# A change to a kernel

A Trainium2 kernel in raw Bass. Each change is traced through the code before it is run; then its result is given, and at the end why.

## The inputs

The reference program's inputs, by name, type and shape:

~~~text
x: float32 [8, 112, 256]
ctx_1024: float32 [8, 375, 256]
g_xattn: float32 [2]
g_ffn: float32 [2]
L0_xattn_Wq: float32 [256, 256]
L0_xattn_Wkv: float32 [256, 512]
L0_xattn_Wp: float32 [256, 256]
L0_xattn_bp: float32 [256]
L0_xattn_ln_g: float32 [16]
L0_xattn_ln_b: float32 [16]
L0_ffn_weight: float32 [256, 256]
L0_ffn_aux_weight1: float32 [256, 256]
L0_ffn_aux_weight2: float32 [256, 256]
L0_ffn_bias: float32 [256]
L1_xattn_Wq1: float32 [256, 512]
L1_xattn_Wk1: float32 [256, 512]
L1_xattn_Wv1: float32 [256, 512]
L1_xattn_Wk2: float32 [256, 512]
L1_xattn_Wv2: float32 [256, 512]
L1_xattn_Wo: float32 [512, 256]
L1_xattn_bo: float32 [256]
L1_ffn_gate_w: float32 [8, 256]
L1_ffn_gate_up_proj: float32 [8, 2048, 256]
L1_ffn_down_proj: float32 [8, 256, 1024]
~~~

## The kernel

This version passes the check below. Parts that the changes do not touch are left out, as marked.

~~~python
import itertools
import numpy as np
import concourse.bass as bass
from concourse import mybir
from contextlib import ExitStack
F = mybir.dt.float32
FR = mybir.dt.float32r
I32 = mybir.dt.int32
U32 = mybir.dt.uint32
ALU = mybir.AluOpType
ACT = mybir.ActivationFunctionType
AX = mybir.AxisListType
NB, NQ, NC, D = 8, 112, 375, 256
H0, H1 = 16, 8
NT = NB * NQ
NE, NI = 8, 1024
KT1 = [(0, 112), (112, 125), (237, 125), (362, 125)]
EPS = 1e-5
NO_ROW = 4096
ROW = D + 2
class Order:
    def __init__(self):
        self.entries, self.ordinal, self.total = [], {}, {}
    def put(self, stage, *i):
        self.total[stage] = self.total.get(stage, 0) + 1
        self.ordinal[(stage, *i)] = self.total[stage]
        self.entries.append((stage, *i))
    def n(self, stage, *i):
        return self.ordinal[(stage, *i)]
class Engine:
    def __init__(self, eng):
        self.eng, self.met = eng, [{}]
    def wait_ge(self, sem, value):
        if self.met[-1].get(sem.name, 0) < value:
            self.eng.wait_ge(sem, value)
            self.met[-1][sem.name] = value
def matmul3(e, out, a, b, start, stop):
    (ah, al), (bh, bl) = a, b
    e.matmul(out, ah, bh, start=start, stop=False)
    e.matmul(out, ah, bl, start=False, stop=False)
    return e.matmul(out, al, bh, start=False, stop=stop)
def f_(ap):
    return ap.bitcast(F)
NPAIR = NB * H1 // 2
LAST_A = 2 * NB - 1
SPLIT_FROM = 2
PAIRED = [(n, f) for n in range(NB, 2 * NB) for f in range(H1 // 2)]
NQUAD = NB * H0 // 4
BANK_USERS = ("xt", "kp", "v", "spk", "spq", "qt2", "ff0", "ff1", "ff2", "k1", "q1", "v1", "obT", "awT", "wo", "f2",
              "rt0", "rt4", "rb")
def emptied_by(stage, *i):
    other = {"rb": "rbc", "obT": "aw", "awT": "aT", "rt0": "rt1", "rt4": "rt5"}
    if stage in ("wo", "f2"):
        return "res", i[0] % NB, 2 if stage == "f2" else 1 if i[0] < NB else 3
    if stage in ("kp", "v"):
        return {"kp": "kq", "v": "vc"}[stage], i[0], i[1]
    return (other.get(stage, stage + "c"), *i)
QUAD = ((-0.75, "S0"), (0.52, "max0"), (3.51, "qt2"), (3.89, "qt2c"), (7.55, "st"), (8.59, "ex"), (10.69, "V0"))
FIRST = ((-30, "stats0", 0), (-29.76, "rs0", 0), (-29, "wq"), (-24.69, "norm", 0, 0), (-25, "gain"),
# ... lines 60 to 69 left out
PREP = ((-37.87, "cs"), (-35.37, "norm", 0), (-32.44, "kp", 1, 0), (-32.74, "xt", 0), (-30.56, "xtc", 0),
# ... lines 71 to 74 left out
VALUES = ((-14.52, "v", 1, 0), (-13.63, "vc", 1), (-0.32, "v", 0, 0), (2.34, "v", 0, 1), (6.34, "vc", 0))
# ... lines 76 to 79 left out
PAIR = ((0.31, "S"), (3.2, "sc"), (9.69, "T"), (13.33, "V"))
PAIR_LAST = ((-1.33, "S"), (4.41, "T"), (9.45, "V"))
# ... lines 82 to 92 left out
TAIL_LAST = ((1.58, "rv"), (4.84, "rb"), (6.92, "rbc"), (8.1, "aT"), (9.72, "wo"), (10.67, "res", 3),
             (12.58, "stats", 3), (13.49, "norm", 3), (14.22, "xt", 3), (14.48, "xtc", 3), (18.76, "rt0"),
             (18.07, "rt1"), (18.88, "rt2"), (19.96, "rt3"), (22.21, "rt4"), (24.61, "rt5"))
SPLIT = ((4.0, 0), (4.72, 1), (6.9, 2), (15.65, 3), (15.74, 4), (22.13, 5))
WARM = {("kp", 0, 1, 0): 36, ("spk", 0, 0): 26, ("spk", 0, 2): 24, ("xt", NB - 1, 3): 18, ("rt4", NB - 1): 26, ("xin", 0): 56}
def attention_order():
    order, timed = Order(), []
    TQ, TP, TL = 5.5, 6.4, 4.4
    T1 = TQ * NQUAD + 4
    def at(time, *entry):
        timed.append((time, len(timed), entry))
# ... lines 104 to 137 left out
def expert_order():
# ... lines 139 to 146 left out
    for c in range(3):
        put("load", 2, c)
    put("xin", 0)
    units = [(x, dc) for x in range(NE) for dc in range(4)]
    for i in range(len(units) + 2):
        if i < len(units):
# ... lines 153 to 156 left out
            if dc == 2 and x + 1 < NE:
                put("xin", x + 1)
                if x + 2 < NE:
                    put("pair", x + 2)
# ... lines 161 to 183 left out
def build(nc, A, out):
    ctx = ExitStack()
    with ctx:
        def sb(name, shape, dt=F):
            return ctx.enter_context(nc.sbuf_tensor(name, shape, dt))
        sems = {}
        def s(name):
            if name not in sems:
                sems[name] = ctx.enter_context(nc.semaphore("s_" + name))
            return sems[name]
        def overlay(size, *groups):
            made = {}
            for group in groups:
                with ExitStack() as own:
                    for name, n, dt in group:
                        made[name] = own.enter_context(nc.sbuf_tensor(name, [128, n], dt))
            sb(groups[0][0][0] + "_all", [128, size])
            return made
        ps = ctx.enter_context(nc.psum_tensor("ps", [128, 8, 512], F))
        ident = sb("ident", [128, 128])
        X = sb("X", [NQ, NB, D])
        XN = sb("XN", [NQ, NB, ROW])
# ... lines 206 to 213 left out
        B = overlay(30720,
# ... lines 215 to 224 left out
        def tile(name, *shape):
            a = B[name][0:shape[0], :]
            if len(shape) == 3:
                a = a.rearrange("p (a b) -> p a b", a=shape[1])
            if len(shape) == 4:
                a = a.rearrange("p (a b c) -> p a b c", a=shape[1], b=shape[2])
            return a
        CT, ZT = tile("CT", 128, 2, 3000), tile("ZT", 128, 4 * ROW)
        KT = [tile(f"KT{i}", 128, 4, 376) for i in range(2)]
        QA, QB = ([tile(f"{n}{i}", 128, 448) for i in range(2)] for n in ("QA", "QB"))
        KN = [tile(f"KN{i}", 125, 4, 512) for i in range(2)]
        kraw = tile("kraw", 125, 2, 512)
        V0 = [tile(f"V0{i}", 125, 3, 512) for i in range(2)]
        KK = [tile(f"KK{i}", 128, 8, 488) for i in range(2)]
        QL = [tile(f"QL{i}", 128, 2, 4, NQ) for i in range(2)]
        VV = [tile(f"VV{i}", 125, 4, 512) for i in range(2)]
        W1 = {n: tile(n, 128, 2, 512) for n in w1n}
        WO = tile("WO", 128, 4, 256)
        WR, WL = [B[f"WR{i}"] for i in range(3)], [B[f"WL{i}"] for i in range(3)]
        WH = [B[f"WH{i}"] for i in range(2)]
        WS, XGf = overlay(3584, [("WS", 3584, F)], [("XGf", 3584, FR)]).values()
        XTf, XTo = overlay(1792, [("XT", 1792, F)], [("XTo", 1536, FR)]).values()
        XT = XTf[:, :].rearrange("p (a b) -> p a b", a=2)
        def cols(o, a, b):
            return WS[:, o:o + a * b].rearrange("p (a b) -> p a b", a=a)
        Wq0, Wkv, Wp = cols(0, 2, 256), cols(512, 2, 512), cols(1536, 2, 256)
        FW = [cols(2048 + 512 * i, 2, 256) for i in range(3)]
        GW = sb("GW", [128, 2, NE])
        bias = sb("bias", [NQ, 3, D])
        PF = sb("P", [128, 5120])
        P = PF[0:NQ, 0:2048].rearrange("p (a b) -> p a b", a=4)
        PT = PF[:, 2048:4736].rearrange("p (a b) -> p a b", a=6)
        PQ = PF[0:125, 1088:5120].rearrange("p (a b) -> p a b", a=3)
# ... lines 258 to 268 left out
        FT, FC = (S2[:, o:o + 512].rearrange("p (a b) -> p a b", a=2) for o in (2048, 2560))
        tt = sb("tt", [NQ, 2, D])
        G, Bt = (S2[0:NQ, i * 256:(i + 1) * 256] for i in range(2))
        CS = [tile(f"CS{i}", 128, 2, 2, 376) for i in range(2)]
# ... lines 273 to 275 left out
        R = {n: sb("r_" + n, [NQ, NB, NE]) for n in ("p", "e1", "o1", "e2", "o2", "p2", "m", "t", "u")}
# ... lines 277 to 284 left out
        tri, ones = sq[0:NQ, 0, 0:NQ], sq[0:NQ, 1, 0:NQ]
        XN2s = [(t[0:NQ, 0:k * ROW].rearrange("p (a b) -> p a b", a=k), k) for t, k in
                ((B["XN2a"], 5), (B["XN2b"], 1), (S2[:, 3072:4096], 2))]
        XN2 = [t[:, i, :] for t, k in XN2s for i in range(k)]
        EX = sb("EX", [128, NE, 3, 2])
        rows_i = sb("rows_i", [128, NE, 3], I32)
        xs = nc.dram_tensor("xs", [NE * NT, ROW], F).ap()
        result = out.rearrange("b q d -> (b q) d")
        def weight(x, t_):
            return EX[:, x, t_, 0:1]
        def result_rows(x, t_):
            return bass.IndirectOffsetOnAxis(ap=rows_i[:, x, t_:t_ + 1], axis=0)
        def scatter_add(e, rows, src):
            return e.indirect_dma_start(result, rows, src, None, bounds_check=NT - 1, oob_is_err=False, compute_op=ALU.add)
        PTf = PF[:, 1536:5120]
        HS = PTf[:, 0:1024]
        SG, H32 = (PTf[:, o:o + 1024].rearrange("p (a b) -> p a b", a=2) for o in (1024, 2048))
        HT = HTf[:, 0:3072].rearrange("p (j v n) -> p j v n", j=3, v=2)
        HTo = (HTf[:, 3072:4096], XTo[:, 0:1024])
        XGT = XGf[:, 0:2048].rearrange("p (j v n) -> p j v n", j=2, v=2)
        XGTo = XTo[:, 1024:1536].rearrange("p (v n) -> p v n", v=2)
        YSo = PTf[:, 3072:3328]
        YS = cols(2048, 4, 256)
        XG = PF[:, 0:1280].rearrange("p (a b) -> p a b", a=5)
# ... lines 309 to 318 left out
        def bank(*entry):
            return 5 + bank_use[entry][0]
        def bank_sem(*entry):
            return s(f"bank{bank_use[entry][0]}")
        def emptied(*entries):
            values = {}
            for entry in entries:
                k, n = bank_use[entry]
                values[k] = max(values.get(k, 0), n)
            return [(s(f"bank{k}"), v) for k, v in values.items()]
        PAIRS = [(0, 1), (2, 3), (4, 7)]
        pair_use = {}
        for entry in moe.entries:
            if entry[0] in ("xin", "up"):
                pair_use[entry] = len(pair_use)
        def pair_done(*entry):
            u = pair_use[entry]
            return s(f"pair{u % 3}"), u // 3 + 1
        def pair(n, f):
            return (n - NB) * (H1 // 2) + f
        def scores_of(n):
            return pair(n, H1 // 2)
        def first_layer_left(w, b):
            w.wait_ge(s("st"), 4 * (NB - 1 + b))
            w.wait_ge(s("av0"), 4 * (NB - 1 + b))
        def split_done(x, c):
            return s("wl"), 6 * x + c + 1
        ONES_SET, PS_SET, ZT_SET, KV_SET, Q_SET, G_SET = 2, 6, 6, 12, 18, 20
        ID_SET, MH_SET, V0_SET, KN1_SET, PAD_SET = 2, 3, 8, 10, 12
        def heads(tile_):
            return tile_.rearrange("p (h d) -> p h d", d=32)
        def keep_warm(e, w, *entry):
            w.wait_ge(s("pool0"), ID_SET)
            for _ in range(WARM.get(entry, 0)):
                e.transpose(ps[:, 0, 0:128], ident[:, :], ident[:, :])
        def context0(e, to, b, j, cs):
            off = j * 125
            for k in range(2):
                if b < SPLIT_FROM:
                    t = e.matmul(to, CT[:, k, b * NC + off:b * NC + off + 125], Wkv[:, k, cs], start=(k == 0),
                                 stop=(k == 1))
                else:
                    t = matmul3(e, to, [CS[b % 2][:, v, k, off:off + 125] for v in range(2)],
                                [W_[:, k, cs] for W_ in Wkvs], k == 0, k == 1)
            return t
        def tensor_attention(e, w):
            def take(*entry):
                k, n = bank_use[entry]
                if n > 1:
                    w.wait_ge(s(f"bank{k}"), n - 1)
                return 5 + k
            for stage, *i in order.entries:
# ... lines 371 to 427 left out
                elif stage == "S0":
                    q, = i
                    b, k = divmod(q, 4)
                    if q >= 2:
                        w.wait_ge(s("ex"), q - 1)
                    if k == 0:
                        for sem_, v in emptied(*(("spk", b, j) for j in range(3)), ("spq", b)):
# ... lines 435 to 460 left out
                elif stage == "V0":
                    q, = i
                    b, k = divmod(q, 4)
                    w.wait_ge(s("ex"), q + 1)
                    if k == 0:
                        if b:
# ... lines 467 to 547 left out
                elif stage == "S":
# ... lines 549 to 551 left out
                    if p == 0:
                        w.wait_ge(s("smax"), NQUAD)
                        w.wait_ge(s("ex"), NQUAD)
                    else:
                        w.wait_ge(s("prob"), 2 * p)
# ... lines 557 to 664 left out
                    t = e.matmul(ps[0:NQ, bk, 8:16], ones[:, :], R["m"][:, b, :], start=True, stop=True)
                    t.then_inc(s("rt4"), 1)
        def tensor_experts(e, w):
            w.wait_ge(s("prob"), 2 * NPAIR)
            w.wait_ge(s("pt_act"), NPAIR)
            w.wait_ge(s("pt_dve"), NPAIR)
            w.wait_ge(s("aT1"), NB)
            for sem_, v in emptied(*bank_use):
                w.wait_ge(sem_, v)
            count = []
            for stage, *i in moe.entries:
                keep_warm(e, w, stage, *i)
                if stage == "xin":
                    x, = i
                    u, j = pair_use[(stage, x)], x % 2
                    bk = PAIRS[u % 3][0]
                    if u >= 3:
                        w.wait_ge(s(f"pair{u % 3}"), u // 3)
                    for t_ in range(2):
                        w.wait_ge(s(f"xg{2 * j + t_}"), 32 * (x // 2 + 1))
                        for k in range(2):
                            t = e.transpose(ps[:, bk, k * 256 + t_ * 128:k * 256 + t_ * 128 + 128],
                                            XG[:, 2 * j + t_, k * 128:(k + 1) * 128], ident[:, :])
                    t.then_inc(s("xin"), 1)
                elif stage == "up":
                    x, dc = i
                    if dc == 2:
                        count.append(count_of(e, w, x))
                    u, j = pair_use[(stage, x, dc)], x % 2
                    if u >= 3:
                        w.wait_ge(s(f"pair{u % 3}"), u // 3)
                    w.wait_ge(*pair_done("xin", x))
                    for part in range(2):
                        for c2 in range(2):
                            for k in range(2):
                                o = k * 2048 + part * 1024 + (2 * dc + c2) * 128
                                w.wait_ge(*split_done(x, o // 1024))
                                t = matmul3(e, ps[:, PAIRS[u % 3][part], c2 * 256:(c2 + 1) * 256],
                                            [WH[x % 2][:, o:o + 128], WL[x % 3][:, o:o + 128]],
                                            [XGT[:, j, v, k * 256:(k + 1) * 256] for v in range(2)], k == 0, k == 1)
                        t.then_inc(s("gate" if part == 0 else "up"), 1)
                elif stage == "down":
                    x, dc = i
                    u = 4 * x + dc
                    w.wait_ge(s("hid"), u + 1)
                    w.wait_ge(*split_done(x, 4 + dc // 2))
                    for t_ in range(2):
                        if dc == 0 and x > 0:
                            w.wait_ge(s(f"yc{t_}"), x)
                        for c2 in range(2):
                            o, wo = c2 * 256 + t_ * 128, 4096 + (2 * dc + c2) * 256
                            t = matmul3(e, ps[:, 5 + t_, 0:256], [HT[:, u % 3, v, o:o + 128] for v in range(2)],
                                        [WH[x % 2][:, wo:wo + 256], WL[x % 3][:, wo:wo + 256]],
                                        dc == 0 and c2 == 0, dc == 3 and c2 == 1)
                        t.then_inc(s("down"), 1)
                elif stage == "over":
                    x, = i
                    with e.If(count[x] > 256):
                        w.met.append(dict(w.met[-1]))
                        pairs_out(w, x)
                        w.wait_ge(s("yc0"), x + 1)
                        w.wait_ge(s("yc1"), x + 1)
                        w.wait_ge(s("xg4"), 32 * (x + 1))
                        tensor_tile(e, w, (WH[x % 2], WL[x % 3]), x)
                        w.met.pop()
                    skipped(e, s("tile_pe"), 6 * x, 6)
                elif stage == "far":
                    count.append(count_of(e, w, NE))
                    with e.If(count[NE] > 384):
                        w.met.append(dict(w.met[-1]))
                        for x in range(NE):
                            with e.If(count[x] > 384):
                                w.met.append(dict(w.met[-1]))
                                pairs_out(w, NE - 1)
                                w.wait_ge(s("yc0"), NE)
                                w.wait_ge(s("yc1"), NE)
                                w.wait_ge(s("far_wl"), 6 * (x + 1))
                                for k in range(4):
                                    w.wait_ge(s("far_x"), 32 * (4 * x + k + 1))
                                    tensor_tile(e, w, (WH[0], WL[0]), NE + 4 * x + k)
                                w.met.pop()
                            skipped(e, s("tile_pe"), 6 * (NE + 4 * x), 24)
                        w.met.pop()
        def counts(e, w):
            return [count_of(e, w, x) for x in range(NE + 1)]
        def count_of(e, w, x):
            w.wait_ge(s("cnt"), 1)
            return e.value_load(cnt[0:1, x:x + 1], min_val=0, max_val=NT)
        def pairs_out(w, x):
            before = [pair_use[q] for q in moe.entries[:moe.entries.index(("over", x))] if q in pair_use]
            for k in range(3):
                w.wait_ge(s(f"pair{k}"), 1 + max(u // 3 for u in before if u % 3 == k))
        def sent_before(w, x, k):
            if k:
                w.wait_ge(s(f"far_y{x}"), 16 * k)
            else:
                w.wait_ge(s("tile_y"), 16 * NE)
                w.wait_ge(s("far_done"), x)
        def skipped(e, sem, before, by):
            with e.Else():
                if before:
                    e.wait_ge(sem, before)
                e.sem_inc(sem, by)
        def tensor_tile(e, w, W, k):
            pe, act, dve = s("tile_pe"), s("tile_act"), s("tile_dve")
            for c in range(2):
                t = e.transpose(ps[:, 5, c * 128:(c + 1) * 128], XG[:, 4, c * 128:(c + 1) * 128], ident[:, :])
            t.then_inc(pe, 1)
            w.wait_ge(dve, 5 * k + 1)
            for q in range(2):
                for part in range(2):
                    for z in range(2):
                        o = z * 2048 + part * 1024 + q * 512
                        t = matmul3(e, ps[:, 2 * q + part, :], [XGTo[:, v, z * 128:(z + 1) * 128] for v in range(2)],
                                    [W_[:, o:o + 512] for W_ in W], z == 0, z == 1)
                t.then_inc(pe, 1)
            for q, bk in ((0, 4), (1, 7)):
                w.wait_ge(dve, 5 * k + 2 + q)
                for c in range(4):
                    t = e.transpose(ps[:, bk, c * 128:(c + 1) * 128], HS[:, (4 * q + c) * 128:(4 * q + c + 1) * 128],
                                    ident[:, :])
                t.then_inc(pe, 1)
            for c in range(8):
                w.wait_ge(dve, 5 * k + 4 + c // 4)
                t = matmul3(e, ps[:, 6, 0:256], [HTo[v][:, c * 128:(c + 1) * 128] for v in range(2)],
                            [W_[:, 4096 + c * 256:4352 + c * 256] for W_ in W], c == 0, c == 7)
            t.then_inc(pe, 1)
            w.wait_ge(act, 6 * k + 6)
        def vector_start(e, w):
            e.memset(KN[0], 0.0).then_inc(s("dve0"), 1)
            w.wait_ge(s("dve0"), 1)
            e.memset(KN[0][:, 0:3, :].rearrange("p t (h d) -> p (t h) d", d=32)[:, :, 16:17], 1.0).then_inc(s("dve0"), 1)
            e.memset(ps[:, 5:8, :], 0.0).then_inc(s("dve0"), 1)
            e.memset(ZT, 0.0).then_inc(s("dve0"), 1)
            e.memset(ps[:, 2:4, :], 0.0).then_inc(s("dve0"), 1)
            w.wait_ge(s("dve0"), 4)
            e.memset(ZT.rearrange("p (a b) -> p a b", b=ROW)[:, :, D + 1:ROW], float(NO_ROW)).then_inc(s("dve0"), 1)
            centre_weights(e, w, Wkv, "in_Wkv", PS_SET)
        def centre_weights(e, w, W, what, at):
            w.wait_ge(s(what), 16)
            for k in range(2):
                h = W[:, k, 0:256].rearrange("p (h d) -> p h d", d=16)
                e.tensor_reduce(S2[:, 960:976], h, AX.X, ALU.add).then_inc(s("dve0"), 1)
                w.wait_ge(s("dve0"), at + 1)
                e.tensor_scalar(S2[:, 976:992], S2[:, 960:976], 1.0 / 16, None, ALU.mult).then_inc(s("dve0"), 1)
                w.wait_ge(s("dve0"), at + 2)
                e.tensor_tensor(h, h, S2[:, 976:992].unsqueeze(2).to_broadcast([128, 16, 16]),
                                ALU.subtract).then_inc(s("dve0"), 1)
                at += 3
            w.wait_ge(s("dve0"), at)
# ... lines 815 to 970 left out
        def context_split(stage, b):
            return b - SPLIT_FROM + 1 if stage == "cs" else NB - SPLIT_FROM + b + 1
        def weights_split(stage, k):
            if stage == "wkv":
                cs = slice(256 * k, 256 * k + 256)
                return Wkv[:, :, cs], Wkvs[0][:, :, cs], Wkvs[1][:, :, cs], k + 1
            return W1["Wv2" if k else "Wk2"], *W2s[k], k + 3
        radd_order = [(x[1], x[2] if x[0] == "res" else 2) for x in order.entries
                      if x[0] == "radd" or x[0] == "res" and x[2] != 2]
        def radd_value(b, r):
            return radd_order.index((b, r)) + 1
        def keys_copy(e, w, b, j):
            w.wait_ge(s("spk"), o_("spk", b, j))
            if b >= 2:
                w.wait_ge(s("sc0"), 4 * (b - 1))
                w.wait_ge(s("st"), 4 * (b - 1))
            dst = KT[b % 2][:, :, j * 125:(j + 1) * 125]
            src = ps[:, bank("spk", b, j), 0:500].rearrange("p (g n) -> p g n", g=4)
            if j == 2:
                t = e.activation(dst, src, ACT.Copy)
            else:
                t = e.tensor_copy(dst, src)
            t.then_inc(bank_sem("spk", b, j), 1)
# ... lines 994 to 1059 left out
        def first_of(e, w, at, src, v, eq, mx, oh):
            w.wait_ge(s("rchain"), at)
            e.tensor_reduce(v, src, AX.X, ALU.max).then_inc(s("rchain"), 1)
            w.wait_ge(s("rchain"), at + 1)
            e.scalar_tensor_tensor(eq, src, v, dec[:, :], ALU.is_equal, ALU.mult).then_inc(s("rchain"), 1)
            w.wait_ge(s("rchain"), at + 2)
            e.tensor_reduce(mx, eq, AX.X, ALU.max).then_inc(s("rchain"), 1)
            w.wait_ge(s("rchain"), at + 3)
            e.tensor_scalar(oh, eq, mx, None, ALU.is_equal).then_inc(s("rchain"), 1)
        def vector_experts(e, w):
# ... lines 1070 to 1079 left out
            for stage, *i in moe.entries:
                if stage == "split":
                    split_low(e, w, *i)
                elif stage == "xin":
                    x, = i
                    u, j = pair_use[(stage, x)], x % 2
                    w.wait_ge(s("xina"), x + 1)
                    e.tensor_tensor(XGT[:, j, 1, :], ps[:, PAIRS[u % 3][0], :], f_(XGT[:, j, 0, :]),
                                    ALU.subtract).then_inc(s(f"pair{u % 3}"), 1)
                elif stage == "up":
                    x, dc = i
                    u, n = pair_use[(stage, x, dc)], 4 * x + dc
                    w.wait_ge(s("up"), n + 1)
                    w.wait_ge(s("silu"), n + 1)
                    e.tensor_tensor(H32[:, n % 2, :], SG[:, n % 2, :], ps[:, PAIRS[u % 3][1], :],
                                    ALU.mult).then_inc(s(f"pair{u % 3}"), 1)
                elif stage == "hid":
                    x, n = i[0], 4 * i[0] + i[1]
                    w.wait_ge(s("hhi"), n + 1)
                    e.tensor_tensor(HT[:, n % 3, 1, :], H32[:, n % 2, :], f_(HT[:, n % 3, 0, :]),
                                    ALU.subtract).then_inc(s("hid"), 1)
                elif stage == "down" and i[1] == 3:
                    x, k = i[0], 2 * (i[0] % 2)
                    w.wait_ge(s("down"), 2 * (4 * x + 3) + 1)
                    if x >= 2:
                        w.wait_ge(s(f"y{k}"), 16 * (x // 2))
                    e.tensor_scalar(YS[:, k, :], ps[:, 5, 0:256], weight(x, 0), None, ALU.mult).then_inc(s("yc0"), 1)
                    if x == NE - 1:
                        w.wait_ge(s("down"), 8 * NE)
                        w.wait_ge(s(f"y{k + 1}"), 16 * (x // 2))
                        e.tensor_scalar(YS[:, k + 1, :], ps[:, 6, 0:256], weight(x, 1), None,
                                        ALU.mult).then_inc(s("yc1"), 1)
                elif stage == "over":
                    x, = i
                    with e.If(count[x] > 256):
                        w.met.append(dict(w.met[-1]))
                        vector_tile(e, w, x)
                        w.met.pop()
                    skipped(e, s("tile_dve"), 5 * x, 5)
                elif stage == "far":
                    with e.If(count[NE] > 384):
                        w.met.append(dict(w.met[-1]))
                        for x in range(NE):
                            with e.If(count[x] > 384):
                                w.met.append(dict(w.met[-1]))
                                for c in range(6):
# ... lines 1126 to 1139 left out
        def vector_tile(e, w, k):
            pe, act, dve = s("tile_pe"), s("tile_act"), s("tile_dve")
            w.wait_ge(act, 6 * k + 1)
            e.tensor_tensor(XGTo[:, 1, :], ps[:, 5, 0:256], f_(XGTo[:, 0, :]), ALU.subtract).then_inc(dve, 1)
            for q in range(2):
                w.wait_ge(pe, 6 * k + 2 + q)
                w.wait_ge(act, 6 * k + 2 + q)
                e.tensor_tensor(HS[:, q * 512:(q + 1) * 512], SG[:, q, :], ps[:, 2 * q + 1, :], ALU.mult).then_inc(dve, 1)
            for q, bk in ((0, 4), (1, 7)):
                o = slice(q * 512, (q + 1) * 512)
                w.wait_ge(act, 6 * k + 4 + q)
                e.tensor_tensor(HTo[1][:, o], ps[:, bk, :], f_(HTo[0][:, o]), ALU.subtract).then_inc(dve, 1)
        def split_low(e, w, x, c):
            cs = slice(c * 1024, (c + 1) * 1024)
            w.wait_ge(s("wh"), 6 * x + c + 1)
            e.tensor_tensor(WL[x % 3][:, cs], WR[x % 3][:, cs], f_(WH[x % 2][:, cs]),
                            ALU.subtract).then_inc(s("wl"), 1)
        def scalar_start(e, w):
            e.dma_start(CT[:, :, 0:375], A["ctxT"].rearrange("(k p) n -> p k n", p=128)[:, :, 0:375]).then_inc(s("in_ct0"), 16)
            e.dma_start(Wq0[:, :, :], A["L0_xattn_Wq"].rearrange("(k p) n -> p k n", p=128)).then_inc(s("in_Wq"), 16)
            e.dma_start(G, A["lng16"].partition_broadcast(NQ)).then_inc(s("in_g"), 16)
            e.dma_start(Bt, A["lnb16"].partition_broadcast(NQ)).then_inc(s("in_bt"), 16)
            e.dma_start(gt[:, 0:2], A["g_xattn"].partition_broadcast(128)).then_inc(s("in_gx"), 16)
            e.dma_start(gt[:, 2:4], A["g_ffn"].partition_broadcast(128)).then_inc(s("in_gf"), 16)
            w.wait_ge(s("in_gx"), 16)
            w.wait_ge(s("in_gf"), 16)
            e.activation(tg[:, :], gt[:, :], ACT.Tanh).then_inc(s("act0"), 1)
        def scalar_attention(e, w):
            for stage, *i in order.entries:
# ... lines 1169 to 1230 left out
                elif stage == "qt2c":
# ... lines 1232 to 1236 left out
                    e.activation(QB[b % 2][:, k * NQ:(k + 1) * NQ], ps[:, bank("qt2", q), 0:NQ],
                                 ACT.Copy).then_inc(bank_sem("qt2", q), 1)
                elif stage == "ex":
                    q, = i
                    w.wait_ge(s("st"), q + 1)
                    if q >= 3:
                        w.wait_ge(s("av0"), q - 2)
                    e.activation(PQ[:, q % 3, :].rearrange("p (g n) -> p g n", g=4), ps[0:125, 0:4, 0:3 * NQ],
                                 ACT.Exp).then_inc(s("ex"), 1)
                elif stage in ("ff0c", "ff1c", "ff2c"):
                    src = stage[:3]
# ... lines 1248 to 1328 left out
        def scalar_experts(e, w):
# ... lines 1330 to 1334 left out
            for stage, *i in moe.entries:
                if stage == "split":
# ... lines 1337 to 1339 left out
                    split_high(e, w, *i)
                elif stage == "xin":
                    x, = i
                    w.wait_ge(s("xin"), x + 1)
                    e.activation(XGT[:, x % 2, 0, :], ps[:, PAIRS[pair_use[(stage, x)] % 3][0], :],
                                 ACT.Copy).then_inc(s("xina"), 1)
                elif stage == "up":
                    x, dc = i
                    n = 4 * x + dc
                    w.wait_ge(s("gate"), n + 1)
                    if n >= 2:
                        w.wait_ge(s("hid"), n - 1)
                    e.activation(SG[:, n % 2, :], ps[:, PAIRS[pair_use[(stage, x, dc)] % 3][0], :],
                                 ACT.Silu).then_inc(s("silu"), 1)
                elif stage == "hid":
                    n = 4 * i[0] + i[1]
                    w.wait_ge(*pair_done("up", *i))
                    if n >= 3:
                        w.wait_ge(s("down"), 2 * (n - 2))
                    e.activation(HT[:, n % 3, 0, :], H32[:, n % 2, :], ACT.Copy).then_inc(s("hhi"), 1)
                elif stage == "down" and i[1] == 3 and i[0] < NE - 1:
                    x, k = i[0], 2 * (i[0] % 2) + 1
                    w.wait_ge(s("down"), 2 * (4 * x + 3) + 2)
                    if x >= 2:
                        w.wait_ge(s(f"y{k}"), 16 * (x // 2))
                    e.activation(YS[:, k, :], ps[:, 6, 0:256], ACT.Copy, scale=weight(x, 1)).then_inc(s("yc1"), 1)
                elif stage == "over":
                    x, = i
                    with e.If(count[x] > 256):
                        w.met.append(dict(w.met[-1]))
                        pairs_out(w, x)
                        if x:
                            w.wait_ge(s("tile_y"), 16 * x)
                        scalar_tile(e, w, x, x)
                        w.met.pop()
                    skipped(e, s("tile_act"), 6 * x, 6)
                elif stage == "far":
                    with e.If(count[NE] > 384):
                        w.met.append(dict(w.met[-1]))
                        for x in range(NE):
                            with e.If(count[x] > 384):
                                w.met.append(dict(w.met[-1]))
                                pairs_out(w, NE - 1)
                                w.wait_ge(s("far_w"), 48 * (x + 1))
                                for c in range(6):
# ... lines 1385 to 1389 left out
                                w.met.pop()
                            with e.Else():
                                e.wait_ge(s("tile_act"), 6 * (NE + 4 * x))
                                e.sem_inc(s("tile_act"), 24)
                                if x:
                                    e.wait_ge(s("far_wh"), 6 * x)
                                e.sem_inc(s("far_wh"), 6)
                        w.met.pop()
        def scalar_tile(e, w, k, x):
            pe, act = s("tile_pe"), s("tile_act")
            w.wait_ge(pe, 6 * k + 1)
            e.activation(XGTo[:, 0, :], ps[:, 5, 0:256], ACT.Copy).then_inc(act, 1)
            for q in range(2):
                w.wait_ge(pe, 6 * k + 2 + q)
                e.activation(SG[:, q, :], ps[:, 2 * q, :], ACT.Silu).then_inc(act, 1)
            for q, bk in ((0, 4), (1, 7)):
                w.wait_ge(pe, 6 * k + 4 + q)
                e.activation(HTo[0][:, q * 512:(q + 1) * 512], ps[:, bk, :], ACT.Copy).then_inc(act, 1)
            w.wait_ge(pe, 6 * k + 6)
            e.activation(YSo, ps[:, 6, 0:256], ACT.Copy, scale=weight(x, 2)).then_inc(act, 1)
        def split_high(e, w, x, c):
            cs = slice(c * 1024, (c + 1) * 1024)
            w.wait_ge(s(f"wg{x % 3}{c // 2}"), 16 * (x // 3 + 1))
            if x >= 2:
                w.wait_ge(s("down"), 8 * (x - 1))
            e.activation(WH[x % 2][:, cs], WR[x % 3][:, cs], ACT.Copy).then_inc(s("wh"), 1)
        def pool_start(e, w):
            e.memset(ident[:, :], 0.0).then_inc(s("pool0"), 1)
            w.wait_ge(s("pool0"), 1)
            e.affine_select(out=ident[:, :], in_=ident[:, :], compare_op=ALU.not_equal, fill=1.0, base=0,
                            pattern=[[-1, 128]], channel_multiplier=1).then_inc(s("pool0"), 1)
            e.memset(mhalf[:, :], -0.5).then_inc(s("pool0"), 1)
            e.memset(YSo, 0.0).then_inc(s("pool0"), 1)
            for k in range(2):
                e.memset(V0[k], 0.0).then_inc(s("pool0"), 1)
                w.wait_ge(s("pool0"), 5 + 2 * k)
                e.memset(V0[k].rearrange("p b (h d) -> p (b h) d", d=32)[:, :, 16:17], 1.0).then_inc(s("pool0"), 1)
            e.memset(KN[1], 0.0).then_inc(s("pool0"), 1)
            w.wait_ge(s("pool0"), 9)
# ... lines 1429 to 1432 left out
        def pool_attention(e, w):
            for stage, *i in order.entries:
# ... lines 1435 to 1468 left out
                elif stage == "rconst":
                    e.iota(ebi[:, 0, :], pattern=[[NT, NE]], base=0, channel_multiplier=0).then_inc(s("rconst"), 1)
                    e.iota(ebi[:, 1, :], pattern=[[-1, NE]], base=NE, channel_multiplier=0).then_inc(s("rconst"), 1)
                    w.wait_ge(s("rconst"), 1)
# ... lines 1473 to 1486 left out
                    w.wait_ge(s("rconst"), 8)
                    e.tensor_copy(XN[:, :, D + 1:ROW], token_i[:, :].unsqueeze(2)).then_inc(s("rconst"), 1)
                    b = 0
                    for to, n in XN2s:
                        e.tensor_copy(to[:, :, D + 1:ROW], token_i[:, b:b + n].unsqueeze(2)).then_inc(s("rconst"), 1)
                        b += n
                elif stage == "sc":
                    p = pair(*i)
                    w.wait_ge(s("rinv"), p + 1)
                    for z in range(2):
                        k = 2 * (p % 2) + z
                        e.tensor_scalar(P[:, k, 0:487], P[:, k, 0:487], rinv[:, k:k + 1], None,
                                        ALU.mult).then_inc(s("psc"), 1)
                elif stage == "rt5":
                    b, = i
                    w.wait_ge(s("norm"), o_("norm", b, 3))
                    w.wait_ge(s("zero"), 16 * 14)
                    w.wait_ge(s("xn2"), b + 1)
                    for z, (i_, rows) in enumerate(((i1, XN[:, b, :]), (i2, XN2[b]))):
                        w.wait_ge(s("rchain"), 24 * b + 21 + 3 * z)
                        e.indirect_dma_start(xs, bass.IndirectOffsetOnAxis(ap=i_[:, b:b + 1], axis=0), rows,
                                             None).then_inc(s("scatter"), 16)
        def rows_of(e, w, x):
            for k in (2 * (x % 2), 2 * (x % 2) + 1):
                w.wait_ge(s(f"xg{k}"), 32 * (x // 2 + 1))
            w.wait_ge(s("xg4"), 32 * (x + 1))
            e.tensor_copy(rows_i[:, x, :], EX[:, x, :, 1]).then_inc(s("rows"), 1)
            w.wait_ge(s("rows"), x + 1)
        def added(w, x):
            w.wait_ge(s("base"), 16 * NB)
            if x >= 0:
                for t_ in range(2):
                    w.wait_ge(s(f"y{2 * (x % 2) + t_}"), 16 * (x // 2 + 1))
                w.wait_ge(s("tile_y"), 16 * (x + 1))
        def pool_experts(e, w):
            for stage, *i in moe.entries:
                if stage == "rows":
                    rows_of(e, w, *i)
                elif stage == "sent":
                    x, = i
                    added(w, x - 1)
                    for t_ in range(2):
                        k = 2 * (x % 2) + t_
                        w.wait_ge(s(f"yc{t_}"), x + 1)
                        scatter_add(e, result_rows(x, t_), YS[:, k, :]).then_inc(s(f"y{k}"), 16)
                elif stage == "oversent":
                    x, = i
# ... lines 1534 to 1538 left out
                elif stage == "far":
                    with e.If(most > 384):
# ... lines 1541 to 1543 left out
                        for x in range(NE):
                            with e.If(count_of(e, w, x) > 384):
                                w.met.append(dict(w.met[-1]))
                                for k in range(4):
                                    n = 4 * x + k
                                    w.wait_ge(s("far_x"), 32 * (n + 1))
                                    e.tensor_copy(rows_i[:, x, 2:3], EX[:, x, 2:3, 1]).then_inc(s("far_rows"), 1)
                                    w.wait_ge(s("far_rows"), n + 1)
                                    w.wait_ge(s("tile_act"), 6 * (NE + n + 1))
# ... lines 1553 to 1563 left out
            def pk(name):
                return A[name].rearrange("(k p) n -> p k n", p=128)
# ... lines 1566 to 1581 left out
        def sync_attention(e, w):
            w.wait_ge(s("dve0"), ZT_SET)
            w.wait_ge(s("sc0"), 8)
            dz = xs.rearrange("(p r) d -> p (r d)", p=128)
            for k in range(14):
                e.dma_start(dz[:, k * 4 * ROW:(k + 1) * 4 * ROW], ZT).then_inc(s("zero"), 16)
            for b in range(NB - 2):
                store_base(e, w, b)
        def store_base(e, w, b):
            w.wait_ge(s("radd"), radd_value(b, 3))
            e.dma_start(out[b], X[:, b, :]).then_inc(s("base"), 16)
        def sync_experts(e, w):
            for stage, *i in moe.entries:
                if stage == "load":
                    x, c = i
                    w.wait_ge(s("v1"), order.total["v1"])
                    if x == 1:
                        w.wait_ge(s("scores"), scores_of(2 * NB - 2))
                        w.wait_ge(s("av"), scores_of(2 * NB - 2))
                    if x == 2:
                        w.wait_ge(s("scores"), scores_of(2 * NB - 1))
                        w.wait_ge(s("wo"), order.total["wo"])
                    if x >= 3:
                        w.wait_ge(s("down"), 8 * (x - 2))
                        w.wait_ge(s("tile_pe"), 6 * (x - 2))
                    src = A["dwnT"][x] if c == 2 else A["gupT"][x, :, c * 2048:(c + 1) * 2048]
                    e.dma_start(WR[x % 3][:, c * 2048:(c + 1) * 2048], src).then_inc(s(f"wg{x % 3}{c}"), 16)
                elif stage == "pair":
                    x, = i
                    w.wait_ge(s("scatter"), 32 * NB)
                    for t_ in range(2):
                        k = 2 * (x % 2) + t_
                        if x >= 2:
                            w.wait_ge(s("xin"), x - 1)
                        row = x * NT + t_ * 128
                        e.dma_start(XG[:, k, :], xs[row:row + 128, 0:D]).then_inc(s(f"xg{k}"), 16)
                        e.dma_start(EX[:, x, t_, :], xs[row:row + 128, D:ROW]).then_inc(s(f"xg{k}"), 16)
                    if x == 1:
                        for b in range(NB - 2, NB):
                            store_base(e, w, b)
                elif stage == "ahead":
                    x, = i
                    if x >= 1:
                        w.wait_ge(s("xg4"), 32 * x)
                        w.wait_ge(s("tile_pe"), 6 * (x - 1) + 1)
                    row = x * NT + 256
                    e.dma_start(XG[:, 4, :], xs[row:row + 128, 0:D]).then_inc(s("xg4"), 16)
                    e.dma_start(EX[:, x, 2, :], xs[row:row + 128, D:ROW]).then_inc(s("xg4"), 16)
                elif stage == "over" and i[0] == 0:
                    count = counts(e, w)
                elif stage == "far":
                    with e.If(count[NE] > 384):
                        w.met.append(dict(w.met[-1]))
                        for x in range(NE):
                            with e.If(count[x] > 384):
                                w.met.append(dict(w.met[-1]))
                                w.wait_ge(s("down"), 8 * NE)
                                w.wait_ge(s("xg4"), 32 * NE)
                                w.wait_ge(s("tile_pe"), 6 * NE)
                                sent_before(w, x, 0)
                                for c in range(3):
                                    src = A["dwnT"][x] if c == 2 else A["gupT"][x, :, c * 2048:(c + 1) * 2048]
                                    e.dma_start(WR[0][:, c * 2048:(c + 1) * 2048], src).then_inc(s("far_w"), 16)
                                for k in range(4):
                                    row = x * NT + 384 + 128 * k
                                    sent_before(w, x, k)
                                    e.dma_start(XG[:, 4, :], xs[row:row + 128, 0:D]).then_inc(s("far_x"), 16)
                                    e.dma_start(EX[:, x, 2, :], xs[row:row + 128, D:ROW]).then_inc(s("far_x"), 16)
                                w.met.pop()
                            with e.Else():
                                if x:
                                    e.wait_ge(s("far_x"), 128 * x)
                                    e.wait_ge(s("far_w"), 48 * x)
                                e.sem_inc(s("far_x"), 128)
                                e.sem_inc(s("far_w"), 48)
                        w.wait_ge(s("far_done"), NE)
                        w.met.pop()
        def sync_end(e, w):
            w.wait_ge(s("base"), 16 * NB)
            for k in range(4):
                w.wait_ge(s(f"y{k}"), 16 * (NE // 2))
            w.wait_ge(s("tile_y"), 16 * NE)
        block = ctx.enter_context(nc.Block())
        @block.sync
        def _(e):
            w = Engine(e)
            sync_start(e, w)
            sync_attention(e, w)
            sync_experts(e, w)
            sync_end(e, w)
        @block.gpsimd
        def _(e):
            w = Engine(e)
            pool_start(e, w)
            pool_attention(e, w)
            pool_experts(e, w)
        @block.scalar
        def _(e):
            w = Engine(e)
            scalar_start(e, w)
            scalar_attention(e, w)
            scalar_experts(e, w)
        @block.vector
        def _(e):
            w = Engine(e)
            vector_start(e, w)
            vector_attention(e, w)
            vector_experts(e, w)
        @block.tensor
        def _(e):
            w = Engine(e)
            tensor_attention(e, w)
            tensor_experts(e, w)
def kernel(**inputs):
# ... lines 1696 to 1701 left out
    host["lng16"] = np.tile(a["L0_xattn_ln_g"], 16)
    host["lnb16"] = np.tile(a["L0_xattn_ln_b"], 16)
# ... lines 1704 to 1708 left out
    for name, v in host.items():
        v = np.ascontiguousarray(v)
        arrays[f"in_{name}"] = v
        args[name] = nc.dram_tensor(f"in_{name}", v.shape, mybir.dt.from_np(v.dtype), kind="ExternalInput").ap()
    out = nc.dram_tensor("out_0", (NB, NQ, D), F, kind="ExternalOutput").ap()
# ... lines 1714 to 1717 left out
~~~

## The check

Each version is built for the chip and then run in the instruction-level simulator with its race detector on. The run must end, and the outputs must be finite and agree with the reference within bounds. A version can fail by a data race, a semaphore race, a deadlock, NaN or inf, wrong values, a read of memory that it has not written, or a refusal by the build. The simulator fills memory that was never written with NaN and refuses most reads of bytes that still belong to an earlier tile.

## Change 1, to the kernel above

~~~diff
--- before.py
+++ after.py
@@ -681,7 +681,7 @@
                     if u >= 3:
                         w.wait_ge(s(f"pair{u % 3}"), u // 3)
                     for t_ in range(2):
-                        w.wait_ge(s(f"xg{2 * j + t_}"), 32 * (x // 2 + 1))
+                        w.wait_ge(s(f"xg{j}"), 16 * (x // 2 + 1))
                         for k in range(2):
                             t = e.transpose(ps[:, bk, k * 256 + t_ * 128:k * 256 + t_ * 128 + 128],
                                             XG[:, 2 * j + t_, k * 128:(k + 1) * 128], ident[:, :])
@@ -724,7 +724,7 @@
                         pairs_out(w, x)
                         w.wait_ge(s("yc0"), x + 1)
                         w.wait_ge(s("yc1"), x + 1)
-                        w.wait_ge(s("xg4"), 32 * (x + 1))
+                        w.wait_ge(s("xg4"), 16 * (x + 1))
                         tensor_tile(e, w, (WH[x % 2], WL[x % 3]), x)
                         w.met.pop()
                     skipped(e, s("tile_pe"), 6 * x, 6)
@@ -1103,6 +1103,7 @@
                     w.wait_ge(s("down"), 2 * (4 * x + 3) + 1)
                     if x >= 2:
                         w.wait_ge(s(f"y{k}"), 16 * (x // 2))
+                    w.wait_ge(s("wts"), 16 * NE)
                     e.tensor_scalar(YS[:, k, :], ps[:, 5, 0:256], weight(x, 0), None, ALU.mult).then_inc(s("yc0"), 1)
                     if x == NE - 1:
                         w.wait_ge(s("down"), 8 * NE)
@@ -1362,6 +1363,7 @@
                     w.wait_ge(s("down"), 2 * (4 * x + 3) + 2)
                     if x >= 2:
                         w.wait_ge(s(f"y{k}"), 16 * (x // 2))
+                    w.wait_ge(s("wts"), 16 * NE)
                     e.activation(YS[:, k, :], ps[:, 6, 0:256], ACT.Copy, scale=weight(x, 1)).then_inc(s("yc1"), 1)
                 elif stage == "over":
                     x, = i
@@ -1406,6 +1408,7 @@
                 w.wait_ge(pe, 6 * k + 4 + q)
                 e.activation(HTo[0][:, q * 512:(q + 1) * 512], ps[:, bk, :], ACT.Copy).then_inc(act, 1)
             w.wait_ge(pe, 6 * k + 6)
+            w.wait_ge(s("wts"), 16 * NE)
             e.activation(YSo, ps[:, 6, 0:256], ACT.Copy, scale=weight(x, 2)).then_inc(act, 1)
         def split_high(e, w, x, c):
             cs = slice(c * 1024, (c + 1) * 1024)
@@ -1507,9 +1510,7 @@
                         e.indirect_dma_start(xs, bass.IndirectOffsetOnAxis(ap=i_[:, b:b + 1], axis=0), rows,
                                              None).then_inc(s("scatter"), 16)
         def rows_of(e, w, x):
-            for k in (2 * (x % 2), 2 * (x % 2) + 1):
-                w.wait_ge(s(f"xg{k}"), 32 * (x // 2 + 1))
-            w.wait_ge(s("xg4"), 32 * (x + 1))
+            w.wait_ge(s("wts"), 16 * NE)
             e.tensor_copy(rows_i[:, x, :], EX[:, x, :, 1]).then_inc(s("rows"), 1)
             w.wait_ge(s("rows"), x + 1)
         def added(w, x):
@@ -1609,24 +1610,24 @@
                 elif stage == "pair":
                     x, = i
                     w.wait_ge(s("scatter"), 32 * NB)
-                    for t_ in range(2):
-                        k = 2 * (x % 2) + t_
-                        if x >= 2:
-                            w.wait_ge(s("xin"), x - 1)
-                        row = x * NT + t_ * 128
-                        e.dma_start(XG[:, k, :], xs[row:row + 128, 0:D]).then_inc(s(f"xg{k}"), 16)
-                        e.dma_start(EX[:, x, t_, :], xs[row:row + 128, D:ROW]).then_inc(s(f"xg{k}"), 16)
+                    j = x % 2
+                    if x >= 2:
+                        w.wait_ge(s("xin"), x - 1)
+                    e.dma_start(XG[:, 2 * j:2 * j + 2, :],
+                                xs[x * NT:x * NT + 256, 0:D].rearrange("(t p) d -> p t d", p=128)).then_inc(s(f"xg{j}"), 16)
                     if x == 1:
+                        for y in range(NE):
+                            e.dma_start(EX[:, y, :, :], xs[y * NT:y * NT + 384, D:ROW].rearrange(
+                                "(t p) d -> p t d", p=128)).then_inc(s("wts"), 16)
                         for b in range(NB - 2, NB):
                             store_base(e, w, b)
                 elif stage == "ahead":
                     x, = i
                     if x >= 1:
-                        w.wait_ge(s("xg4"), 32 * x)
+                        w.wait_ge(s("xg4"), 16 * x)
                         w.wait_ge(s("tile_pe"), 6 * (x - 1) + 1)
                     row = x * NT + 256
                     e.dma_start(XG[:, 4, :], xs[row:row + 128, 0:D]).then_inc(s("xg4"), 16)
-                    e.dma_start(EX[:, x, 2, :], xs[row:row + 128, D:ROW]).then_inc(s("xg4"), 16)
                 elif stage == "over" and i[0] == 0:
                     count = counts(e, w)
                 elif stage == "far":
@@ -1636,7 +1637,7 @@
                             with e.If(count[x] > 384):
                                 w.met.append(dict(w.met[-1]))
                                 w.wait_ge(s("down"), 8 * NE)
-                                w.wait_ge(s("xg4"), 32 * NE)
+                                w.wait_ge(s("xg4"), 16 * NE)
                                 w.wait_ge(s("tile_pe"), 6 * NE)
                                 sent_before(w, x, 0)
                                 for c in range(3):
@@ -1661,6 +1662,7 @@
             for k in range(4):
                 w.wait_ge(s(f"y{k}"), 16 * (NE // 2))
             w.wait_ge(s("tile_y"), 16 * NE)
+            w.wait_ge(s("xg4"), 16 * NE)
         block = ctx.enter_context(nc.Block())
         @block.sync
         def _(e):
~~~

### Trace

1. The hunks in order.
 - PE `xin`: the waits move from `xg{2j+t_}` at 32 per use to `xg{j}` at 16 per use. XG slots 2j and 2j+1 are read.
 - PE `over`: the `xg4` threshold goes from 32(x+1) to 16(x+1).
 - Vector `down`: adds a wait for `wts` at 16*NE = 128 before `weight(x, 0)`.
 - Scalar `down`: the same before `weight(x, 1)`.
 - `scalar_tile`: the same before `weight(x, 2)`.
 - Pool `rows_of`: three `xg` waits removed, one `wts` wait added; reads EX[:, x, :, 1].
 - Sync `pair`: four DMAs become one into XG[:, 2j:2j+2, :]. At x == 1, eight DMAs fill all of EX.
 - Sync `ahead`: its EX DMA goes, and the self-wait becomes 16x.
 - Sync `far`: the `xg4` total becomes 16*NE.
 - `sync_end`: waits for `xg4` at 128.

2. Shapes of the new pair DMA. XG is PF[:, 0:1280] as 5 slots of 256, so XG[:, 2j:2j+2, :] is [128, 2, 256]. The source `xs[x*NT : x*NT+256, 0:D]` is [256, 256], and "(t p) d -> p t d" with p=128 gives [128, 2, 256]. Element (p, t) is row x*896 + 128t + p, which is what the old `row = x * NT + t_ * 128` placed in slot 2j+t. The SBUF side keeps partitions in dim 0 and its later dims stay inside the row, as the Trainium skill's DMA page demands. The operand is legal and the mapping unchanged.

3. Shapes of the EX DMAs. EX is [128, 8, 3, 2], and EX[:, y, :, :] is [128, 3, 2]. The source rows y*896 to y*896+383, columns 256:258, become [128, 3, 2]. For y=7 the last row is 6272+383 = 6655, below 7168. Element (p, 2) is row y*896+256+p, the row that the removed `ahead` DMA used. Each DMA has 384 runs of 8 bytes, 24 per engine over 16 engines, far below the 65,535 limit. No bound is broken.

4. Who wrote those xs bytes? `zero` fills xs, `rt5` waits `zero` at 16*14 before scattering, and `pair` waits `scatter` at 32*NB = 256, the sum of 16 scatters of 16. The `wts` DMAs come after that wait on the same Sync stream, so all eight experts' rows have landed by then.

5. Thresholds of `xg0` and `xg1`. Expert 0 raises xg0 to 16, expert 2 to 32, expert 6 to 64; PE waits 16*(x//2+1) = 16, 32, ..., 64. Expert 7 gives xg1 = 64, matching 16*(3+1). Could expert 2's increments help meet expert 0's wait? Sync waits `xin` >= x-1 = 1 before pair 2, and PE incremented `xin` only after its own wait at 16 on xg0. At x=7 Sync waits xin >= 6, so expert 5 has been transposed. The same wait protects the slots from overwriting while PE reads, since xin >= x-1 covers expert x-2. Only one DMA per semaphore is in flight.

6. `xg4`. `ahead` x=0 brings 16; x=1 waits 16 and `tile_pe` >= 1; x=7 waits 112 and tile_pe >= 37. PE in `over` x waits 16(x+1): 16, 64 for x=3, 128 for x=7. A later increment is ordered behind that wait, because Sync needs 6(x-1)+1 from PE, raised after PE's transposes in `tensor_tile` or by `skipped`. When the branch is not taken no engine but Sync observes the load; Sync's next `ahead` or the added final wait does. `far` overwrites XG[:, 4] only after 128.

7. `wts` shares one semaphore among eight DMAs in flight. The skill warns that intermediate values say nothing of which DMA landed. Every printed wait asks 16*NE = 128, the full sum, so none can pass early or by the wrong increments.

8. Every EX reader. Vector reads `weight(x, 0)`, and at x=7 `weight(x, 1)`, after the wait in the same branch. Scalar `down` waits before the activation for x=0..6. `scalar_tile` waits before slot 2. In a branch, `met` is a copy that is popped, so a wait emitted only inside an If is not credited outside. Pool `rows_of` waits before its copy.

9. The removed Pool waits also carried order for XG[:, 4] and the slots. Does Pool need it? `rows_of` touches only EX and rows_i; each rows_i[:, x, :] is written once there. `sent` still waits `yc`, `added` and `base`. No printed access of Pool still depends on the vanished `xg` edges. Part of `oversent` and of Pool's `far` is left out.

10. Far writes EX[:, x, 2, :] again on `far_x`. Is this ordered after the `wts` write? Sync first takes `sent_before`, `tile_y` >= 128. Pool's `oversent` follows its `rows` stages by the order list, partly left out; Sync also waits `down` >= 64 and `tile_pe` >= 48. PE reaches expert 7's `down` only after `yc0` >= 7, which Vector raises after seeing wts = 128. That printed chain orders the overwrite after the first loads. Earlier slot-2 readers are behind `tile_y`, whose increments are in left-out lines.

11. Deadlock: Vector's expert 0 result now needs pair 1 to be issued. Printed `expert_order` adds `pair` x+2 while processing x, so pair 1 belongs to the lines before the loop, which are partly left out. Pair 1 waits only `scatter`; the `wts` DMAs precede `store_base`, so the `radd` waits cannot block them. PE's `up` and `down` for expert 0 need no EX, and `load` 3 waits `down` >= 8, raised without EX. No cycle appears.

12. PF aliasing: XG slots 0 to 3 are written under the same `scatter` wait and in the same pairs as before. EX is its own `sb` tensor, so loading experts 2 to 7 early overwrites nothing else.

13. The riskiest new access is the early read of EX by three engines from eight concurrent DMAs; `w.wait_ge(s("wts"), 16 * NE)` in front of each printed read closes it. No fault was found, and the residual doubt lies in left-out EX or `xg` users. The forecast is that the version should pass.

Verdict before the run: it passes the check (chance of passing: 90 in 100).

### Result

The version passed the check. It also gave the right result on a Trainium2 chip.

## Why change 1 passed

A near version failed with a semaphore race:

~~~text
SemaphoreRace: Pool (I-926) waits for semaphore $135 s_ex >= 128, which can be met by SP (I-115) (incremented it to 48), SP (I-116) (incremented it to 64), SP (I-117) (incremented it to 80), SP (I-118) (incremented it to 96), SP (I-119) (incremented it to 112), SP (I-120) (incremented it to 128) and also by SP (I-117) (incremented it to 80), SP (I-118) (incremented it to 96), SP (I-119) (incremented it to 112), SP (I-120) (incremented it to 128), SP (I-121) (incremented it to 144), SP (I-122) (incremented it to 160): on hardware the wait may pass after either.
~~~

From that version to this one:

~~~diff
--- before.py
+++ after.py
@@ -1104,5 +1104,5 @@
                     if x >= 2:
                         w.wait_ge(s(f"y{k}"), 16 * (x // 2))
-                    w.wait_ge(s("ex"), 16 * NE)
+                    w.wait_ge(s("wts"), 16 * NE)
                     e.tensor_scalar(YS[:, k, :], ps[:, 5, 0:256], weight(x, 0), None, ALU.mult).then_inc(s("yc0"), 1)
                     if x == NE - 1:
@@ -1364,5 +1364,5 @@
                     if x >= 2:
                         w.wait_ge(s(f"y{k}"), 16 * (x // 2))
-                    w.wait_ge(s("ex"), 16 * NE)
+                    w.wait_ge(s("wts"), 16 * NE)
                     e.activation(YS[:, k, :], ps[:, 6, 0:256], ACT.Copy, scale=weight(x, 1)).then_inc(s("yc1"), 1)
                 elif stage == "over":
@@ -1409,5 +1409,5 @@
                 e.activation(HTo[0][:, q * 512:(q + 1) * 512], ps[:, bk, :], ACT.Copy).then_inc(act, 1)
             w.wait_ge(pe, 6 * k + 6)
-            w.wait_ge(s("ex"), 16 * NE)
+            w.wait_ge(s("wts"), 16 * NE)
             e.activation(YSo, ps[:, 6, 0:256], ACT.Copy, scale=weight(x, 2)).then_inc(act, 1)
         def split_high(e, w, x, c):
@@ -1511,5 +1511,5 @@
                                              None).then_inc(s("scatter"), 16)
         def rows_of(e, w, x):
-            w.wait_ge(s("ex"), 16 * NE)
+            w.wait_ge(s("wts"), 16 * NE)
             e.tensor_copy(rows_i[:, x, :], EX[:, x, :, 1]).then_inc(s("rows"), 1)
             w.wait_ge(s("rows"), x + 1)
@@ -1619,5 +1619,5 @@
                         for y in range(NE):
                             e.dma_start(EX[:, y, :, :], xs[y * NT:y * NT + 384, D:ROW].rearrange(
-                                "(t p) d -> p t d", p=128)).then_inc(s("ex"), 16)
+                                "(t p) d -> p t d", p=128)).then_inc(s("wts"), 16)
                         for b in range(NB - 2, NB):
                             store_base(e, w, b)
@@ -1663,4 +1663,5 @@
                 w.wait_ge(s(f"y{k}"), 16 * (NE // 2))
             w.wait_ge(s("tile_y"), 16 * NE)
+            w.wait_ge(s("xg4"), 16 * NE)
         block = ctx.enter_context(nc.Block())
         @block.sync
~~~

The `wts` part of the change depends on one number: eight EX loads, each adding 16, must bring a semaphore to exactly `16 * NE` = 128. It could most easily break if that semaphore already held something. `.then_inc(s("wts"), 16)` keeps it right: `s(name)` returns one semaphore per name, and no other printed line raises "wts", so 128 means all eight loads have landed.

The near version used `s("ex")`. Attention already raises that name: the exponential ends in `.then_inc(s("ex"), 1)`, and `w.wait_ge(s("ex"), NQUAD)` expects 8*16/4 = 32. The loads then start from 32, so the total is 160, not 128. The message shows this: SP (I-115) reaches 48, SP (I-120) reaches 128, SP (I-122) reaches 160. Pool's wait in `rows_of` can thus be met by the first six loads, or by later ones, and EX for the last experts need not have landed. The Scalar and Vector waits used the same name and threshold; the message names only Pool's.

The rule that, with DMA increments in flight as here, a threshold must count every increment, earlier users' included, that is ordered neither after the wait nor after the increments that the wait counts, comes from the code and the message. The Trainium skill's DMA page adds that with several DMAs in flight on one semaphore only the full count shows the data landed. The near version's effect on a chip is not run.

The trace in hindsight. The forecast was right. Step 7 decided it: 8 times 16 is 128, so no `wts` wait passes early. It never asked whether the name already had a user, which is where the near version failed, so it closed the risk by count only.

Step 8 is false in "Every EX reader": its list omits Pool's `far` copy `e.tensor_copy(rows_i[:, x, 2:3], EX[:, x, 2:3, 1])`, which waits for `far_x` at 32*(n+1).

Steps 9 and 10 rested partly on left-out `oversent` and `tile_y` lines, and step 11 on left-out `expert_order` lines. The pass settles, for the simulator, the doubts about deadlock and left-out users on the paths that the run took; the chip's result was also right.

To carry over. When a change puts new DMA increments on a semaphore named through a shared lookup such as `s(name)`, search for every earlier user of that name and check that the threshold counts every increment, not only the new ones, that is ordered neither after the wait nor after the increments that the wait counts.
